# A change to a kernel

A Trainium2 kernel in raw Bass. Each change is traced through the code before it is run; then its result is given, and at the end why.

## The inputs

From the reference program:

~~~python
kernel_name = 'mk_gnn_resnorm_d1_gnn_r8_7d9113'
_drawn_inputs = setup_inputs
def setup_inputs(seed: int=0):
    np.random.seed(seed)
    _w = jnp.asarray
    def _rec_inputs():
        import jax
        import jax.numpy as jnp
        _gk = jax.random.key(seed)
        x = -0.000202 + 1 * jax.random.normal(jax.random.fold_in(_gk, 1), (6250, 128), jnp.float32)
        src = jax.random.randint(jax.random.fold_in(_gk, 2), (100000,), 0, 6250, jnp.int32)
        dst = jax.random.randint(jax.random.fold_in(_gk, 3), (100000,), 0, 6250, jnp.int32)
        _o = jnp.argsort(dst, stable=True)
        src = src[_o]
        dst = dst[_o]
        edge_attr_10 = 0.000254407 + 0.99978 * jax.random.normal(jax.random.fold_in(_gk, 11), (100000, 10), jnp.float32)
        return (x, src, dst, edge_attr_10)
    x, src, dst, edge_attr_10 = _rec_inputs()
    def _L0_gnn_setup():
        import jax, jax.numpy as jnp
        import numpy as np
        N_NODES = 6250
        N_EDGES = 100000
        NODE_DIM = 128
        EDGE_DIM = 10
        IN_DIM = 2 * NODE_DIM + EDGE_DIM
        BN_EPS = 1e-05
        key = jax.random.key(seed)
        ks = jax.random.split(key, 8)
        h = jax.random.normal(ks[0], (N_NODES, NODE_DIM), dtype=jnp.float32)
        edge_index = jax.random.randint(ks[1], (2, N_EDGES), 0, N_NODES, dtype=jnp.int64)
        edge_feat = jax.random.normal(ks[2], (N_EDGES, EDGE_DIM), dtype=jnp.float32)
        scale = 1.0 / np.sqrt(IN_DIM)
        gate_w = jax.random.normal(ks[3], (IN_DIM, NODE_DIM), dtype=jnp.float32) * scale
        gate_b = jax.random.normal(ks[4], (NODE_DIM,), dtype=jnp.float32) * scale
        cand_w = jax.random.normal(ks[5], (IN_DIM, NODE_DIM), dtype=jnp.float32) * scale
        cand_b = jax.random.normal(ks[6], (NODE_DIM,), dtype=jnp.float32) * scale
        bn_gamma = jnp.ones((NODE_DIM,), dtype=jnp.float32)
        bn_beta = jnp.zeros((NODE_DIM,), dtype=jnp.float32)
        return {'h': h, 'edge_index': edge_index, 'edge_feat': edge_feat, 'gate_w': gate_w, 'gate_b': gate_b, 'cand_w': cand_w, 'cand_b': cand_b, 'bn_gamma': bn_gamma, 'bn_beta': bn_beta}
    _L0_gnn_all = _L0_gnn_setup()
    _L0_gnn_in = {k: v for k, v in _L0_gnn_all.items() if k in ('gate_w', 'gate_b', 'cand_w', 'cand_b', 'bn_gamma', 'bn_beta')}
    del _L0_gnn_all
    return {'x': x, 'src': src, 'dst': dst, 'edge_attr_10': edge_attr_10, 'L0_gnn_gate_w': _L0_gnn_in['gate_w'], 'L0_gnn_gate_b': _L0_gnn_in['gate_b'], 'L0_gnn_cand_w': _L0_gnn_in['cand_w'], 'L0_gnn_cand_b': _L0_gnn_in['cand_b'], 'L0_gnn_bn_gamma': _L0_gnn_in['bn_gamma'], 'L0_gnn_bn_beta': _L0_gnn_in['bn_beta']}
def setup_inputs(seed=0):
    import zlib
    import numpy as np
    out = dict(_drawn_inputs(seed))
    spreads = {'L0_gnn_bn_gamma': (1.0, 0.2), 'L0_gnn_bn_beta': (0.0, 0.1)}
    factors = {'L0_gnn_gate_b': 8.0, 'L0_gnn_cand_b': 8.0}
    for name, (base, spread) in spreads.items():
        noise = np.random.default_rng([zlib.crc32(name.encode()), seed]).standard_normal(out[name].shape)
        drawn = base * np.exp(spread * noise) if base else spread * noise
        out[name] = jnp.asarray(drawn.astype(out[name].dtype))
    for name, factor in factors.items():
        out[name] = (out[name] * factor).astype(out[name].dtype)
    return out
~~~

## The kernel

This version passes the check below. Parts that the changes do not touch are left out, as marked.

~~~python
from contextlib import ExitStack
import concourse.bass as bass
from concourse import mybir
P = 128
ALU = mybir.AluOpType
ACT = mybir.ActivationFunctionType
F32 = mybir.dt.float32
BF16 = mybir.dt.bfloat16
I32 = mybir.dt.int32
U32 = mybir.dt.uint32
AX_X = mybir.AxisListType.X
BN_EPS = 1e-5
LN_EPS = 1e-5
def gnn_kernel(nc, x, src, dst, edge_attr, gate_w, gate_b, cand_w, cand_b, gamma, beta, out):
    N, D = x.shape
    E, A = edge_attr.shape
    D2 = 2 * D
    NB = -(-N // P)
    LAST = N - (NB - 1) * P
    assert D == P and NB % 2 == 1 and NB % 7 == 0
    CH = 17
    EP = -(-E // (P * 2 * CH)) * 2 * CH
    TAIL = E - (P - 1) * EP
    assert 0 < TAIL <= EP
    STAGES = EP // CH
    STAGES1 = 8
    COLS = [(0, STAGES1 * CH), (STAGES1 * CH, EP)]
    EARLY = NB - (STAGES - STAGES1)
    assert STAGES % 2 == 0 and STAGES1 % 2 == 0 and EARLY >= 4
    K = 6 * A
    LO = K // 2
    DST = LO + 1
    REC = DST + 1
    KB = K + 3
    G = 4
    RING = 4
    OHR = 8
    tiles = (E + NB * (P - 1)) // P
    GROUPS = -(-tiles // (G * OHR)) * OHR
    T = GROUPS * G
    ITERS = GROUPS // OHR
    GROWS = G * P
    SPARE = T * P
    assert EP - TAIL <= P
    GH = G.bit_length() - 1
    FILL = 8
    FROWS = T // FILL
    NCH = 7
    CB = NB // NCH
    CW = CB * D
    PE_BLOCKS = 16
    PE_SQUARES = 24
    LN_LAG = 5
    ACT_OUT = 5
    with ExitStack() as ctx:
        def sb(name, shape, dt=F32):
            return ctx.enter_context(nc.sbuf_tensor(name, shape, dt))
        def psum(name, shape, dt=F32):
            return ctx.enter_context(nc.psum_tensor(name, shape, dt))
        def sem(name):
            return ctx.enter_context(nc.semaphore(name))
        records = nc.dram_tensor("records", [SPARE + GROWS * P // G, REC], F32, kind="Internal").ap()
        dst_table = nc.dram_tensor("dst_table", [NB * P, D2], F32, kind="Internal").ap()
        ident = sb("ident", [P, P])
        below = sb("below", [P, P])
        upto = sb("upto", [P, P])
        ones = sb("ones", [P, P])
        node_iota = sb("node_iota", [P, P])
        tile_iota = sb("tile_iota", [NB, T])
        w_src = sb("w_src", [P, D2])
        w_dst = sb("w_dst", [P, D2])
        w_edge = sb("w_edge", [A + 1, D2])
        w_parts = sb("w_parts", [A + 1, 3, D2], BF16)
        w_stack = sb("w_stack", [KB, D2], BF16)
        ident_bf = sb("ident_bf", [P, P], BF16)
        minus_ident = sb("minus_ident", [P, P], BF16)
        gamma_row = sb("gamma_row", [1, D2])
        gb = sb("gb", [P, D2])
        ranking = sb("ranking", [P, 7 * EP])
        def rank_buf(k, dt=F32):
            return ranking[:, k * EP:(k + 1) * EP] if dt is F32 else ranking[:, k * EP:(k + 1) * EP].bitcast(dt)
        src_i, dst_i, lo_i, row_i = (rank_buf(k, I32) for k in range(4))
        lo_f, pos, spare = (rank_buf(k) for k in (4, 5, 6))
# ... lines 84 to 92 left out
        tile_block = sb("tile_block", [1, GROUPS, G])
        BITS = (NB - 1).bit_length()
        assert BITS * G <= 24
        packed = sb("packed", [1, GROUPS])
        group_blocks = sb("group_blocks", [1, GROUPS], I32)
        stage = sb("stage", [P, 2, CH, REC])
        stage_row = sb("stage_row", [P, 2, CH], I32)
        x_in = sb("x_in", [P, RING, D])
        x_t = sb("x_t", [P, 2, D])
        src_parts = sb("src_parts", [P, NB * 3 * D2], BF16)
        dst_out = sb("dst_out", [P, RING, D2])
        shared = sb("shared", [P, EP * A])
        attr = shared[:, :].rearrange("p (t a) -> p t a", a=A)
        rec = sb("rec", [P, RING, G, REC])
        assert RING * G * D2 + G * P <= 7 * EP
        hot_t = ranking[:, 7 * EP - G * P:].bitcast(BF16).rearrange("p (b n) -> p b n", b=2)
        dst_rows = ranking[:, 0:RING * G * D2].rearrange("p (r j d) -> p r j d", r=RING, j=G)
        hot = sb("hot", [P, OHR, G * P])
        assert FROWS * REC + 2 * D2 <= OHR * G * P
        fill = hot[:, :, :].rearrange("p u n -> p (u n)")[:, 0:FROWS * REC].rearrange("p (r c) -> p r c", c=REC)
        src_rest = hot[:, :, :].rearrange("p u n -> p (u n)")[:, OHR * G * P - 2 * D2:].rearrange("p (b d) -> p b d", b=2)
        attr_t = sb("attr_t", [KB, 2, G * P], BF16)
        GW = G * D2
        z = shared[:, 0:2 * GW].rearrange("p (s w) -> p s w", s=2)
        neg = shared[:, 2 * GW:4 * GW].rearrange("p (s w) -> p s w", s=2)
        parts = shared[:, 4 * GW:6 * GW].rearrange("p (s w) -> p s w", s=2)
        message = shared[:, 6 * GW:7 * GW].rearrange("p (s w) -> p s w", s=2)
        assert 7 * GW <= EP * A
# ... lines 121 to 125 left out
        BUF = (0, 1, 0, 1, 0, 1, 2)
# ... lines 127 to 140 left out
        z_ps = psum("z_ps", [P, 2, GW])
        hot_ps = psum("hot_ps", [P, G * P])
        attr_ps = psum("attr_ps", [P, G * P])
        sum_ps = psum("sum_ps", [P, 2, G * D])
        def src_ps(b):
            return z_ps[:, b, 0:D2]
        def dst_ps(b):
            return z_ps[:, b, 512:512 + D2]
        def src_part(nb, k):
            return src_parts[:, bass.ds(nb * (3 * D2) + k * D2, D2)]
        S = {}
        def mk(*names):
            for n in names:
                S[n] = sem(n)
            return [S[n] for n in names]
        (src_loaded, dst_loaded, attr_loaded, weights_loaded, consts_ready, gate_turned) = mk(
            "src_loaded", "dst_loaded", "attr_loaded", "weights_loaded", "consts_ready", "gate_turned")
        (cleared, src_split, counted, rows_ready, base_ps, base_step) = mk(
            "cleared", "src_split", "counted", "rows_ready", "base_ps", "base_step")
# ... lines 160 to 162 left out
        x_loaded = [sem(f"x_loaded{i}") for i in range(RING)]
        dst_stored = [sem(f"dst_stored{i}") for i in range(RING)]
        late_x_loaded = [sem(f"late_x_loaded{i}") for i in range(2)]
        late_dst_stored = [sem(f"late_dst_stored{i}") for i in range(2)]
        (x_turned, x_t_ready, maps_done, src_read, dst_read, rest_ready, middle_ready, low_ready) = mk(
            "x_turned", "x_t_ready", "maps_done", "src_read", "dst_read", "rest_ready", "middle_ready", "low_ready")
        (eq_done, scan_done, placed, idents_ready, w_split, w_stacked, attr_ps_ready, parts_staged) = mk(
            "eq_done", "scan_done", "placed", "idents_ready", "w_split", "w_stacked", "attr_ps_ready", "parts_staged")
        rec_loaded = [sem(f"rec_loaded{i}") for i in range(RING)]
        gathered = [sem(f"gathered{i}") for i in range(RING)]
        (hot_ready, turned, hot_t_ready, z_done, z_added, logs_ready, parts_ready, gate_ready,
         message_ready, summed, agg_added) = mk(
            "hot_ready", "turned", "hot_t_ready", "z_done", "z_added", "logs_ready", "parts_ready",
            "gate_ready", "message_ready", "summed", "agg_added")
# ... lines 177 to 191 left out
        def after(eng, semaphore, value):
            if not isinstance(value, int) or value > 0:
                eng.wait_ge(semaphore, value)
        U = OHR
        def steps(eng, lag, step, count=GROUPS, peeled=1):
            for it in range(peeled):
                for u in range(U):
                    step(it * U, u)
            if peeled < count // U:
                with eng.Fori(peeled, count // U) as it:
                    for u in range(U):
                        step(it * U, u)
            for u in range(count % U + lag):
                step(count - count % U, u)
        def live(base, u, lag, count=GROUPS):
            return not isinstance(base, int) or 0 <= base + u - lag < count
        def fills(base, u, lag, inc):
            return base * (inc // RING) + ((u - lag) // RING + 1) * inc
        def blocks_of(engine, g):
            word = nc.values_load(group_blocks[0:1, bass.ds(g, 1)], engines=(engine,), min_val=0, max_val=(1 << BITS * G) - 1,
                                  skip_runtime_bounds_check_because="each block was capped before they were packed")
            return [((word >> (BITS * j)) & ((1 << BITS) - 1)).with_bounds(min_val=0, max_val=NB - 1) for j in range(G)]
        block = ctx.enter_context(nc.Block())
        @block.sync
        def _(sp):
            sp.wait_ge(cleared, 1)
            sp.dma_start(src_i[0:P - 1, :], src[0:(P - 1) * EP].rearrange("(p t) -> p t", t=EP)).then_inc(src_loaded, 16)
            sp.dma_start(src_i[P - 1:P, 0:TAIL], src[(P - 1) * EP:E].rearrange("(p t) -> p t", p=1)).then_inc(src_loaded, 16)
            def load_block(base, u):
                nb, r = base + u, u % RING
                after(sp, x_turned, nb - RING + 1)
                sp.dma_start(x_in[:, r, :], x[bass.ds(nb * P, P), :]).then_inc(x_loaded[r], 16)
            def store_block(base, u):
                nb, r = base + u - 6, (u - 6) % RING
                sp.wait_ge(dst_read, nb + 1)
                sp.dma_start(dst_table[bass.ds(nb * P, P), :], dst_out[:, r, :]).then_inc(dst_stored[r], 16)
            def blocks_step(base, u):
                if live(base, u, 0, EARLY):
                    load_block(base, u)
                if live(base, u, 6, EARLY):
                    store_block(base, u)
                if base == 0 and u == 5:
                    sp.wait_ge(cleared, 4)
                    sp.dma_start(shared[0:P - 1, :], edge_attr[0:(P - 1) * EP, :].rearrange("(p t) a -> p (t a)", t=EP)).then_inc(attr_loaded, 16)
                    sp.dma_start(shared[P - 1:P, 0:TAIL * A], edge_attr[(P - 1) * EP:E, :].rearrange("(p t) a -> p (t a)", p=1)).then_inc(attr_loaded, 16)
                    sp.dma_start(dst_i[0:P - 1, :], dst[0:(P - 1) * EP].rearrange("(p t) -> p t", t=EP)).then_inc(dst_loaded, 16)
                    sp.dma_start(dst_i[P - 1:P, 0:TAIL], dst[(P - 1) * EP:E].rearrange("(p t) -> p t", p=1)).then_inc(dst_loaded, 16)
            steps(sp, 6, blocks_step, EARLY)
            sp.wait_ge(w_split, 5)
            for n, k in enumerate((0, 1, 2, 0, 1, 0)):
                sp.dma_start(w_stack[n * A:(n + 1) * A, :], w_parts[0:A, k, :]).then_inc(w_stacked, 16)
            for k in range(3):
                sp.dma_start(w_stack[K + k:K + k + 1, :], w_parts[A:A + 1, k, :]).then_inc(w_stacked, 16)
            def late_load(i, h, rows=P):
                nb = i * 2 + (EARLY + h)
                sp.wait_ge(x_turned, nb - 1)
                sp.dma_start(x_in[0:rows, h, :], x[bass.ds(nb * P, rows), :]).then_inc(late_x_loaded[h], 16)
            def late_store(i, h):
                nb = i * 2 + (EARLY + h)
                sp.wait_ge(dst_read, nb + 1)
                sp.dma_start(dst_table[bass.ds(nb * P, P), :], dst_out[:, h, :]).then_inc(late_dst_stored[h], 16)
            LATE = (NB - EARLY) // 2
# ... lines 254 to 268 left out
            def load_records(base, u):
                g, r = base + u, u % RING
                after(sp, z_added, g - RING + 1)
                sp.dma_start(rec[:, r, :, :].rearrange("p j c -> p (j c)"),
                             rec_in[bass.ds(g, 1)].rearrange("g p w -> (g p) w")).then_inc(rec_loaded[r], 16)
# ... lines 274 to 287 left out
        def _(pool):
            pool.iota(node_iota[:, :], pattern=[[1, P]], base=0, channel_multiplier=0,
                      allow_small_or_imprecise_dtypes=True).then_inc(consts_ready, 1)
            pool.iota(tile_iota[:, :], pattern=[[1, T]], base=0, channel_multiplier=0,
                      allow_small_or_imprecise_dtypes=True).then_inc(consts_ready, 1)
            pool.iota(pos[:, :], pattern=[[1, EP]], base=SPARE - TAIL, channel_multiplier=0,
                      allow_small_or_imprecise_dtypes=True).then_inc(consts_ready, 1)
            pool.memset(ones[:, :], 1.0).then_inc(consts_ready, 1)
            pool.memset(attr_t[:, :, :], 1.0).then_inc(consts_ready, 1)
            pool.wait_ge(consts_ready, 5)
            pool.affine_select(out=ident[:, :], in_=ones[:, :], compare_op=ALU.is_equal, fill=0.0, base=0,
                               pattern=[[-1, P]], channel_multiplier=1).then_inc(consts_ready, 1)
            pool.affine_select(out=below[:, :], in_=ones[:, :], compare_op=ALU.is_gt, fill=0.0, base=0,
                               pattern=[[1, P]], channel_multiplier=-1).then_inc(consts_ready, 1)
            pool.affine_select(out=upto[:, :], in_=ones[:, :], compare_op=ALU.is_ge, fill=0.0, base=0,
                               pattern=[[1, P]], channel_multiplier=-1).then_inc(consts_ready, 1)
            pool.wait_ge(gate_turned, 3)
            pool.tensor_copy(w_parts[:, 0, :], w_edge[:, :]).then_inc(w_split, 1)
            pool.wait_ge(w_split, 1)
            pool.tensor_tensor(w_edge[:, :], w_edge[:, :], w_parts[:, 0, :], ALU.subtract).then_inc(w_split, 1)
            pool.wait_ge(w_split, 2)
            pool.tensor_copy(w_parts[:, 1, :], w_edge[:, :]).then_inc(w_split, 1)
            pool.wait_ge(w_split, 3)
            pool.tensor_tensor(w_edge[:, :], w_edge[:, :], w_parts[:, 1, :], ALU.subtract).then_inc(w_split, 1)
            pool.wait_ge(w_split, 4)
            pool.tensor_copy(w_parts[:, 2, :], w_edge[:, :]).then_inc(w_split, 1)
            def split_table(base, u):
                s = base + u
                if live(base, u, 2, EARLY):
                    pool.wait_ge(src_read, s - 1)
                    pool.tensor_tensor(src_rest[:, u % 2, :], src_rest[:, u % 2, :], src_part(s - 2, 0), ALU.subtract).then_inc(rest_ready, 1)
                if live(base, u, 3, EARLY):
                    pool.wait_ge(middle_ready, s - 2)
                    pool.tensor_tensor(src_part(s - 3, 2), src_rest[:, (u - 3) % 2, :], src_part(s - 3, 1), ALU.subtract).then_inc(low_ready, 1)
            steps(pool, 3, split_table, EARLY)
            pool.wait_ge(filled, 16 * FILL)
            with pool.Fori(0, STAGES // 2) as i:
                for h in range(2):
                    pool.wait_ge(parts_staged, i * 6 + (h * 3 + 3))
                    pool.sem_inc(taken_up, 1)
                    for c in range(CH):
                        pool.indirect_dma_start(
                            out=records, out_offset=bass.IndirectOffsetOnAxis(ap=stage_row[:, h, c:c + 1], axis=0),
                            in_=stage[:, h, c, :], in_offset=None).then_inc(scattered[h], 16)
            def gather(g, r, it):
                pool.wait_ge(rec_loaded[r], it)
                pool.sem_inc(taken_up, 1)
                for j in range(G):
                    pool.indirect_dma_start(
                        out=dst_rows[:, r, j, :], out_offset=None, in_=dst_table,
                        in_offset=bass.IndirectOffsetOnAxis(ap=rec[:, r, j, DST:DST + 1].bitcast(I32), axis=0),
                    ).then_inc(gathered[r], 16)
# ... lines 340 to 346 left out
            def chunk(a, c):
                return a[:, c * CW:(c + 1) * CW]
            def node_scales(c):
                nodes = slice(c * CB, (c + 1) * CB)
                pool.wait_ge(mv_ready, 2 * c + 2)
                pool.wait_ge(f_rstd, 2 * c + 2)
                newton_step(pool, nc.gpsimd, node_rstd[:, nodes], node_var[:, nodes], node_newton[:, nodes], node_newton_done, 4 * c)
                pool.tensor_tensor(node_shift[:, nodes], node_mv[:, nodes, 0], node_rstd[:, nodes], ALU.mult).then_inc(node_product, 1)
                pool.wait_ge(node_product, c + 1)
                pool.tensor_scalar(node_shift[:, nodes], node_shift[:, nodes], -1.0, None, ALU.mult).then_inc(f_shift, 1)
            pool.wait_ge(xs_loaded, 32)
            pool.wait_ge(gb_ready, 1)
            for c in range(NCH):
                pool.tensor_tensor(chunk(x_beta, c).rearrange("p (b d) -> p b d", d=D), chunk(xs, c).rearrange("p (b d) -> p b d", d=D),
                                   gb[:, D:D2].unsqueeze(1).to_broadcast([P, CB, D]), ALU.add).then_inc(x_beta_ready, 1)
            for c in range(NCH):
                pool.wait_ge(f_log, c + 1)
# ... lines 364 to 369 left out
        def _(act):
            for k, (w, b) in enumerate(((gate_w, gate_b), (cand_w, cand_b))):
                cols = slice(k * D, (k + 1) * D)
                act.dma_start(w_src[:, cols], w[0:D, :]).then_inc(weights_loaded, 16)
                act.dma_start(w_dst[:, cols], w[D:2 * D, :]).then_inc(weights_loaded, 16)
                act.dma_start(w_edge[0:A, cols], w[2 * D:2 * D + A, :]).then_inc(weights_loaded, 16)
                act.dma_start(w_edge[A:A + 1, cols], b.rearrange("(a d) -> a d", a=1)).then_inc(weights_loaded, 16)
            act.dma_start(gamma_row[:, 0:D], gamma.rearrange("(a d) -> a d", a=1)).then_inc(weights_loaded, 16)
            act.dma_start(gamma_row[:, D:D2], beta.rearrange("(a d) -> a d", a=1)).then_inc(weights_loaded, 16)
            act.wait_ge(weights_loaded, 160)
            for w in (w_src, w_dst, w_edge):
                nc.scalar.activation(w[:, 0:D], w[:, 0:D], ACT.Copy, scale=-1.0).then_inc(gate_turned, 1)
            act.wait_ge(cleared, 3)
            rec_fill = records[0:SPARE, :].rearrange("(i p r) c -> i p (r c)", p=P, r=FROWS)
            for i in range(FILL):
                act.dma_start(rec_fill[i], fill[:, :, :].rearrange("p r c -> p (r c)")).then_inc(filled, 16)
            def evacuate(base, u):
                s = base + u
                if live(base, u, 0, EARLY):
                    b = u % 2
                    act.wait_ge(x_turned, s + 1)
                    after(act, maps_done, s - 1)
                    nc.scalar.copy(x_t[:, b, :], sum_ps[:, b, 0:P]).then_inc(x_t_ready, 1)
                if live(base, u, 2, EARLY):
                    nb, b, r = s - 2, u % 2, (u - 2) % RING
                    act.wait_ge(maps_done, s - 1)
                    after(act, low_ready, s - 3)
                    nc.scalar.copy(src_rest[:, b, :], src_ps(b))
                    nc.scalar.copy(src_part(nb, 0), src_ps(b)).then_inc(src_read, 1)
                    if live(base, u, 2 + RING, EARLY + RING):
                        act.wait_ge(dst_stored[r], fills(base, u, 2 + RING, 16))
                    nc.scalar.copy(dst_out[:, r, :], dst_ps(b)).then_inc(dst_read, 1)
                if live(base, u, 3, EARLY):
                    act.wait_ge(rest_ready, s - 2)
                    nc.scalar.copy(src_part(s - 3, 1), src_rest[:, (u - 3) % 2, :]).then_inc(middle_ready, 1)
            steps(act, 3, evacuate, EARLY)
            act.wait_ge(dst_loaded, 32)
            stage_bf = stage[:, :, :, :].bitcast(BF16)
            def stage_columns(t0, h, i):
                after(act, scattered[h], i * (16 * CH))
                cols = bass.ds(t0, CH)
                def part(first, copies, value):
                    act.wait_ge(attr_ps_ready, value)
                    nc.scalar.copy(stage_bf[:, h, :, first * A:(first + copies) * A].rearrange("p t (k a) -> p t k a", a=A),
                                   (attr_ps, hot_ps)[h][:, 0:CH * A].rearrange("p (t a) -> p t a", a=A).unsqueeze(2)
                                   .to_broadcast([P, CH, copies, A])).then_inc(parts_staged, 1)
                part(0, 3, i * 6 + (3 * h + 1))
                nc.scalar.copy(stage[:, h, :, LO:LO + 1].rearrange("p t c -> p (t c)"), lo_f[:, cols])
                nc.scalar.copy(stage[:, h, :, DST:DST + 1].bitcast(I32).rearrange("p t c -> p (t c)"), dst_i[:, cols])
                nc.scalar.copy(stage_row[:, h, :], row_i[:, cols])
                part(3, 2, i * 6 + (3 * h + 2))
                part(5, 1, i * 6 + (3 * h + 3))
            def late_block(i, h, rows=P):
                nb = i * 2 + (EARLY - STAGES1 + h)
                act.wait_ge(x_turned, nb + 1)
                act.wait_ge(maps_done, nb)
                nc.scalar.copy(x_t[:, h, 0:rows], sum_ps[:, h, 0:rows]).then_inc(x_t_ready, 1)
                act.wait_ge(maps_done, nb + 1)
                act.wait_ge(low_ready, nb)
                nc.scalar.copy(src_rest[:, h, :], src_ps(h))
                nc.scalar.copy(src_part(nb, 0), src_ps(h)).then_inc(src_read, 1)
                after(act, late_dst_stored[h], i * 16 - STAGES1 // 2 * 16)
                nc.scalar.copy(dst_out[:, h, :], dst_ps(h)).then_inc(dst_read, 1)
                act.wait_ge(rest_ready, nb + 1)
                nc.scalar.copy(src_part(nb, 1), src_rest[:, h, :]).then_inc(middle_ready, 1)
            act.wait_ge(rows_ready, 1)
            for k in range(STAGES1):
# ... lines 437 to 440 left out
            def later_stages(i, last=P):
                for h in range(2):
                    stage_columns(i * (2 * CH) + h * CH, h, i)
                    late_block(i, h, last if h else P)
# ... lines 445 to 449 left out
            def step(base, u):
                s = base + u
                b = (u - 1) % 2
                def log_part(n, to, source, function, **scaling):
                    if live(base, u, 3):
                        act.wait_ge(*((logs_ready, s * 3 + (n - 9)) if n else (z_added, s - 2)))
                        nc.scalar.activation(to[:, b, :], source[:, b, :], function, **scaling).then_inc(logs_ready, 1)
                if live(base, u, 3):
                    after(act, parts_ready, s - 4)
                log_part(0, neg, z, ACT.Abs)
                if live(base, u, 1):
                    act.wait_ge(turned, s)
                    after(act, z_done, s - 2)
                    nc.scalar.copy(hot_t[:, b, :], hot_ps[:, :])
                log_part(1, neg, neg, ACT.Exp, scale=-1.0)
                if live(base, u, 1):
                    nc.scalar.copy(attr_t[0:K, b, :], attr_ps[0:K, :]).then_inc(hot_t_ready, 1)
                log_part(2, neg, neg, ACT.Ln, bias=1.0)
                if live(base, u, 4):
                    b = (u - 4) % 2
                    act.wait_ge(parts_ready, s - 3)
                    gate = parts[:, b, :].rearrange("p (j d) -> p j d", d=D2)[:, :, 0:D]
                    nc.scalar.activation(gate, gate, ACT.Exp, scale=-1.0).then_inc(gate_ready, 1)
# ... lines 473 to 508 left out
        def _(dve):
            v = nc.vector
            v.memset(src_i[96:P, TAIL:EP], NB * P).then_inc(cleared, 1)
            v.memset(dst_i[96:P, TAIL:EP], 0).then_inc(cleared, 1)
            v.memset(fill[:, :, :], 0.0).then_inc(nstep, 1)
            dve.wait_ge(nstep, 1)
            v.memset(fill[:, :, LO:LO + 1], -1.0).then_inc(cleared, 1)
            v.memset(shared[96:P, TAIL * A:EP * A], 0.0).then_inc(cleared, 1)
            dve.wait_ge(src_loaded, 32)
            v.tensor_scalar(row_i[:, :], src_i[:, :], 7, None, ALU.logical_shift_right).then_inc(src_split, 1)
            dve.wait_ge(src_split, 1)
            v.tensor_copy(hi_f[:, :], row_i[:, :]).then_inc(src_split, 1)
            dve.wait_ge(src_split, 2)
            dve.wait_ge(consts_ready, 8)
            def count_seven(b0):
                for k in range(7):
                    b = b0 + k
                    after(dve, counted, b - 1 if k else b)
                    v.tensor_scalar(eqb[:, BUF[k], :], hi_f[:, :], node_iota[:, bass.ds(b, 1)], 0.0, ALU.is_equal, ALU.add,
                                    accum_out=count[:, bass.ds(b, 1)]).then_inc(counted, 1)
# ... lines 529 to 531 left out
            v.tensor_scalar(lo_i[:, :], src_i[:, :], P - 1, None, ALU.bitwise_and).then_inc(src_split, 1)
            v.tensor_copy(ident_bf[:, :], ident[:, :]).then_inc(idents_ready, 1)
            v.tensor_scalar(minus_ident[:, :], ident[:, :], -1.0, None, ALU.mult).then_inc(idents_ready, 1)
            dve.wait_ge(src_split, 3)
            v.tensor_copy(lo_f[:, :], lo_i[:, :]).then_inc(src_split, 1)
            dve.wait_ge(base_ps, 1)
            v.tensor_scalar(total_f[:, :], attr_ps[0:NB, NB:NB + 1], float(P - 1), None, ALU.add).then_inc(base_step, 1)
            dve.wait_ge(base_step, 1)
            v.tensor_copy(total_i[:, :], total_f[:, :]).then_inc(base_step, 1)
# ... lines 541 to 546 left out
            dve.wait_ge(base_ps, 2)
            v.tensor_scalar(first[:, :], attr_ps[:, 256:256 + NB], float(P), -1.0, ALU.mult, ALU.add).then_inc(base_step, 1)
            v.tensor_copy(block_end[:, :], attr_ps[0:NB, 256 + NB:257 + NB]).then_inc(base_step, 1)
            dve.wait_ge(base_step, 7)
# ... lines 551 to 555 left out
                def equal(b, k):
                    v.tensor_scalar(eq[:, k, t0:t1], hi_f[:, t0:t1], node_iota[:, bass.ds(b, 1)], None,
                                    ALU.is_equal).then_inc(eq_done, 1)
# ... lines 559 to 611 left out
            def step(base, u):
                s = base + u
                if live(base, u, 7):
                    at = blocks_of(mybir.EngineType.DVE, s - 7)
                def add_sum(j):
                    if live(base, u, 7):
                        if j == 0:
                            dve.wait_ge(summed, s - 6)
                        else:
                            dve.wait_ge(agg_added, (s - 7) * G + j)
                        part = agg[:, bass.ds(at[j] * D, D)]
                        v.tensor_tensor(part, part, sum_ps[:, (u - 7) % 2, j * D:(j + 1) * D], ALU.add).then_inc(agg_added, 1)
                if live(base, u, 3):
                    r, b = (u - 3) % RING, (u - 3) % 2
                    dve.wait_ge(gathered[r], fills(base, u, 3, 16 * G))
                    dve.wait_ge(z_done, s - 2)
                    after(dve, parts_ready, s - 4)
                    v.tensor_tensor(z[:, b, :], z_ps[:, b, :], dst_rows[:, r, :, :].rearrange("p j d -> p (j d)"),
                                    ALU.add).then_inc(z_added, 1)
                if live(base, u, 7):
                    after(dve, agg_added, (s - 7) * G)
                add_sum(0)
                if live(base, u, 0):
                    r = u % RING
                    dve.wait_ge(rec_loaded[r], fills(base, u, 0, 16))
                    after(dve, summed, s - OHR + 1)
                    v.tensor_tensor(hot[:, u, :].rearrange("p (j n) -> p j n", n=P),
                                    node_iota[:, :].unsqueeze(1).to_broadcast([P, G, P]),
                                    rec[:, r, :, LO:LO + 1].to_broadcast([P, G, P]), ALU.is_equal).then_inc(hot_ready, 1)
                add_sum(1)
                if live(base, u, 4):
                    b = (u - 4) % 2
                    dve.wait_ge(logs_ready, s * 3 - 9)
                    after(dve, message_ready, s - 5)
                    v.scalar_tensor_tensor(out=parts[:, b, :], in0=z[:, b, :], scalar=0.0, in1=neg[:, b, :], op0=ALU.max,
                                           op1=ALU.add).then_inc(parts_ready, 1)
                add_sum(2)
                if live(base, u, 5):
                    b = (u - 5) % 2
                    dve.wait_ge(gate_ready, s - 4)
                    after(dve, summed, s - 6)
                    halves = parts[:, b, :].rearrange("p (j d) -> p j d", d=D2)
                    v.tensor_tensor(message[:, b, :].rearrange("p (j d) -> p j d", d=D), halves[:, :, 0:D],
                                    halves[:, :, D:D2], ALU.mult).then_inc(message_ready, 1)
                add_sum(3)
            steps(dve, 7, step)
            def blocks(a, c):
                return a[:, c * CW:(c + 1) * CW].rearrange("p (b d) -> p b d", d=D)
            def over_blocks(a, b0, b1):
                return a[:, b0 * D:b1 * D].rearrange("p (b d) -> p d b", d=D)
            def every_block(a):
                return a.unsqueeze(1).to_broadcast([P, CB, D])
# ... lines 664 to 716 left out
        def _(pe):
            def tables(base, u):
                s = base + u
                if live(base, u, 0, EARLY):
                    r, b = u % RING, u % 2
                    pe.wait_ge(x_loaded[r], fills(base, u, 0, 16))
                    after(pe, x_t_ready, s - 1)
                    pe.transpose(sum_ps[:, b, 0:P], x_in[:, r, :], ident[:, :]).then_inc(x_turned, 1)
                if live(base, u, 1, EARLY):
                    b = (u - 1) % 2
                    pe.wait_ge(x_t_ready, s)
                    after(pe, src_read, s - 2)
                    after(pe, dst_read, s - 2)
                    pe.matmul(src_ps(b), x_t[:, b, :], w_src[:, :], start=True, stop=True)
                    pe.matmul(dst_ps(b), x_t[:, b, :], w_dst[:, :], start=True, stop=True).then_inc(maps_done, 1)
            def ranks_start():
                pe.wait_ge(counted, NB)
                pe.matmul(attr_ps[:, 0:NB], below[:, :], count[:, :], start=True, stop=True)
                pe.matmul(attr_ps[0:NB, NB:NB + 1], count[:, :], ones[:, 0:1], start=True, stop=True).then_inc(base_ps, 1)
                pe.wait_ge(base_step, 5)
                pe.matmul(attr_ps[:, 256:256 + NB], ones[0:NB, :], tiles_below[:, :], start=True, stop=True)
                pe.matmul(attr_ps[0:NB, 256 + NB:257 + NB], upto[0:NB, 0:NB], block_tiles[:, :], start=True, stop=True).then_inc(base_ps, 1)
            def early_tables(base, u):
                if base == 0 and u == RING:
                    ranks_start()
                tables(base, u)
            pe.wait_ge(consts_ready, 8)
            pe.wait_ge(weights_loaded, 160)
            pe.wait_ge(gate_turned, 3)
            steps(pe, 1, early_tables, EARLY)
            pe.wait_ge(base_step, 9)
            pe.wait_ge(x_t_ready, EARLY)
            for k in range(2):
                mm = pe.matmul(sum_ps[0:1, k, 0:T // 2], ones[0:NB, 0:1], begun[:, k * (T // 2):(k + 1) * (T // 2)],
                               start=True, stop=True)
            mm.then_inc(base_ps, 1)
            stage_bf = stage[:, :, :, :].bitcast(BF16)
            def split_columns(h, i):
                to = (attr_ps, hot_ps)[h][:, 0:CH * A]
                for k in range(3):
                    if k:
                        pe.wait_ge(parts_staged, i * 6 + (h * 3 + k))
                    else:
                        after(pe, parts_staged, i * 6 + (h * 3 - 3))
                    mm = pe.matmul(to, ident[:, :], shared[:, bass.ds(i * (2 * CH * A) + h * CH * A, CH * A)], start=True,
                                   stop=k == 0)
                    for n in range(k):
                        mm = pe.matmul(to, minus_ident[:, :], stage_bf[:, h, :, 3 * n * A:(3 * n + 1) * A], start=False,
                                       stop=n == k - 1)
                    mm.then_inc(attr_ps_ready, 1)
            def late_tables(i, h, rows=P):
                nb = i * 2 + (EARLY - STAGES1 + h)
                pe.wait_ge(late_x_loaded[h], i * 16 - (STAGES1 // 2 - 1) * 16)
                pe.transpose(sum_ps[:, h, 0:rows], x_in[0:rows, h, :], ident[0:rows, 0:rows]).then_inc(x_turned, 1)
                pe.wait_ge(x_t_ready, nb + 1)
                pe.wait_ge(src_read, nb)
                pe.wait_ge(dst_read, nb)
                pe.matmul(src_ps(h), x_t[:, h, :], w_src[:, :], start=True, stop=True)
                pe.matmul(dst_ps(h), x_t[:, h, :], w_dst[:, :], start=True, stop=True).then_inc(maps_done, 1)
            pe.wait_ge(idents_ready, 2)
            pe.wait_ge(attr_loaded, 32)
            for k in range(STAGES1):
                split_columns(k % 2, k // 2)
            pe.wait_ge(tile_blocks_ready, 1)
            pe.matmul(sum_ps[:, 0, 0:D2], ones[0:1, :], gamma_row[:, :], start=True, stop=True).then_inc(gb_ps, 1)
            pe.wait_ge(gb_ready, 1)
            def later_stages(i, last=P):
                for h in range(2):
                    split_columns(h, i)
                    late_tables(i, h, last if h else P)
            with pe.Fori(STAGES1 // 2, STAGES // 2 - 1) as i:
                later_stages(i)
            later_stages(STAGES // 2 - 1, LAST)
            pe.wait_ge(low_ready, NB)
            pe.wait_ge(w_stacked, 144)
            def step(base, u):
                s = base + u
                if live(base, u, 2):
                    at = blocks_of(mybir.EngineType.PE, s - 2)
                if live(base, u, 1):
                    pe.wait_ge(hot_ready, s)
                    after(pe, hot_t_ready, s - 1)
                    for j in range(G):
                        pe.transpose(hot_ps[:, j * P:(j + 1) * P], hot[:, (u - 1) % OHR, j * P:(j + 1) * P], ident[:, :])
                        mm = pe.matmul(attr_ps[0:K, j * P:(j + 1) * P], rec[:, (u - 1) % RING, j, 0:LO].bitcast(BF16), ident_bf[:, :],
                                       start=True, stop=True)
                    mm.then_inc(turned, 1)
                if live(base, u, 2):
                    b = (u - 2) % 2
                    pe.wait_ge(hot_t_ready, s - 1)
                    after(pe, z_added, s - 3)
                    for j in range(G):
                        to = z_ps[:, b, j * D2:(j + 1) * D2]
                        pe.matmul(to, attr_t[:, b, j * P:(j + 1) * P], w_stack[:, :], start=True, stop=False)
                        for k in range(3):
                            mm = pe.matmul(to, hot_t[:, b, j * P:(j + 1) * P],
                                           src_parts[:, bass.ds(at[j] * (3 * D2) + k * D2, D2)], start=False, stop=k == 2)
                    mm.then_inc(z_done, 1)
                if live(base, u, 6):
                    pe.wait_ge(message_ready, s - 5)
                    after(pe, agg_added, (s - 7) * G)
                    o, b = (u - 6) % OHR, (u - 6) % 2
                    for j in range(G):
                        mm = pe.matmul(sum_ps[:, b, j * D:(j + 1) * D], hot[:, o, j * P:(j + 1) * P],
                                       message[:, b, j * D:(j + 1) * D], start=True, stop=True)
                    mm.then_inc(summed, 1)
            steps(pe, 6, step)
            def node_sums(a, blocks, to, chunk_ready=None):
                for c in range(blocks // G):
                    if chunk_ready is not None:
                        pe.wait_ge(chunk_ready, -(-(c + 1) * G // CB))
                    pe.matmul(to, ones[:, :], a[:, c * G * D:(c + 1) * G * D], start=c == 0, stop=False)
            pe.wait_ge(agg_added, T)
            node_sums(agg, PE_BLOCKS, sum_ps[:, 0, :])
            pe.wait_ge(part_sum, 1)
            pe.matmul(sum_ps[:, 0, 0:D], ones[:, :], rstd[:, :], start=False, stop=True).then_inc(col_sum, 1)
            node_sums(sq, PE_SQUARES, sum_ps[:, 1, :], squared)
            pe.wait_ge(squared, NCH)
            pe.matmul(sum_ps[:, 1, 0:D], ones[0:LAST, :], sq[0:LAST, (NB - 1) * D:NB * D], start=False, stop=False)
            pe.wait_ge(part_sq, 1)
            pe.matmul(sum_ps[:, 1, 0:D], ones[:, :], mean[:, :], start=False, stop=True).then_inc(sq_sum, 1)
_INS = ['x', 'src', 'dst', 'edge_attr_10', 'L0_gnn_gate_w', 'L0_gnn_gate_b', 'L0_gnn_cand_w', 'L0_gnn_cand_b',
        'L0_gnn_bn_gamma', 'L0_gnn_bn_beta']
def kernel(**inputs):
# ... lines 841 to 846 left out
    for name in _INS:
        a = _np.ascontiguousarray(inputs[name])
        arrays[f"in_{name}_dram"] = a
        args.append(nc.dram_tensor(f"in_{name}_dram", a.shape, _mybir.dt.from_np(a.dtype), kind="ExternalInput").ap())
    shape = tuple(inputs['x'].shape)
    args.append(nc.dram_tensor("out_0_dram", shape, _mybir.dt.float32, kind="ExternalOutput").ap())
# ... lines 853 to 856 left out
~~~

## The check

Each version is built for the chip and then run in the instruction-level simulator with its race detector on. The run must end, and the outputs must be finite and agree with the reference within bounds. A version can fail by a data race, a semaphore race, a deadlock, NaN or inf, wrong values, a read of memory that it has not written, or a refusal by the build. The simulator fills memory that was never written with NaN and refuses most reads of bytes that still belong to an earlier tile. The race detector takes semaphore waits and drains, with what follows from them, as order. Queue order serves between TensorE's matmuls and transposes, except in the row-tile case below; on another engine it does not order a compute instruction's write after an earlier compute instruction's read, whatever the distance. It also counts as data races, when nothing orders them, two engines on one PSUM bank and 32-partition quadrant, reads included; two matmuls from different row tiles of one tiling mode into one bank and quadrant; and two Pool instructions in which different Q7 cores both read or both write the same 16 partitions, the cores being counted from each operand's start partition. A wait on an engine's compute instruction covers its earlier compute instructions. Most reads of SBUF or PSUM bytes last written under another tensor's name are refused, padding included.

## Change 1, to the kernel above

~~~diff
--- before.py
+++ after.py
@@ -28,10 +28,11 @@
     EARLY = NB - (STAGES - STAGES1)
     assert STAGES % 2 == 0 and STAGES1 % 2 == 0 and EARLY >= 4
     K = 6 * A
-    LO = K // 2
-    DST = LO + 1
-    REC = DST + 1
-    KB = K + 3
+    LO = K
+    KR = K + 4
+    DST = KR // 2 - 1
+    REC = KR // 2
+    assert 2 * KR == P and N < 1 << 14
     G = 4
     RING = 4
     OHR = 8
@@ -69,9 +70,10 @@
         tile_iota = sb("tile_iota", [NB, T])
         w_src = sb("w_src", [P, D2])
         w_dst = sb("w_dst", [P, D2])
-        w_edge = sb("w_edge", [A + 1, D2])
-        w_parts = sb("w_parts", [A + 1, 3, D2], BF16)
-        w_stack = sb("w_stack", [KB, D2], BF16)
+        w_edge = sb("w_edge", [A, D2])
+        bias_row = sb("bias_row", [1, D2])
+        w_parts = sb("w_parts", [A, 3, D2], BF16)
+        w_stack = sb("w_stack", [P, D2], BF16)
         ident_bf = sb("ident_bf", [P, P], BF16)
         minus_ident = sb("minus_ident", [P, P], BF16)
         gamma_row = sb("gamma_row", [1, D2])
@@ -96,6 +98,7 @@
         packed = sb("packed", [1, GROUPS])
         group_blocks = sb("group_blocks", [1, GROUPS], I32)
         stage = sb("stage", [P, 2, CH, REC])
+        stage_bf = stage[:, :, :, :].bitcast(BF16)
         stage_row = sb("stage_row", [P, 2, CH], I32)
         x_in = sb("x_in", [P, RING, D])
         x_t = sb("x_t", [P, 2, D])
@@ -104,6 +107,7 @@
         shared = sb("shared", [P, EP * A])
         attr = shared[:, :].rearrange("p (t a) -> p t a", a=A)
         rec = sb("rec", [P, RING, G, REC])
+        rec_bf = rec[:, :, :, :].bitcast(BF16)
         assert RING * G * D2 + G * P <= 7 * EP
         hot_t = ranking[:, 7 * EP - G * P:].bitcast(BF16).rearrange("p (b n) -> p b n", b=2)
         dst_rows = ranking[:, 0:RING * G * D2].rearrange("p (r j d) -> p r j d", r=RING, j=G)
@@ -111,7 +115,7 @@
         assert FROWS * REC + 2 * D2 <= OHR * G * P
         fill = hot[:, :, :].rearrange("p u n -> p (u n)")[:, 0:FROWS * REC].rearrange("p (r c) -> p r c", c=REC)
         src_rest = hot[:, :, :].rearrange("p u n -> p (u n)")[:, OHR * G * P - 2 * D2:].rearrange("p (b d) -> p b d", b=2)
-        attr_t = sb("attr_t", [KB, 2, G * P], BF16)
+        attr_t = sb("attr_t", [P, 2, G // 2 * P], BF16)
         GW = G * D2
         z = shared[:, 0:2 * GW].rearrange("p (s w) -> p s w", s=2)
         neg = shared[:, 2 * GW:4 * GW].rearrange("p (s w) -> p s w", s=2)
@@ -166,8 +170,8 @@
         late_dst_stored = [sem(f"late_dst_stored{i}") for i in range(2)]
         (x_turned, x_t_ready, maps_done, src_read, dst_read, rest_ready, middle_ready, low_ready) = mk(
             "x_turned", "x_t_ready", "maps_done", "src_read", "dst_read", "rest_ready", "middle_ready", "low_ready")
-        (eq_done, scan_done, placed, idents_ready, w_split, w_stacked, attr_ps_ready, parts_staged) = mk(
-            "eq_done", "scan_done", "placed", "idents_ready", "w_split", "w_stacked", "attr_ps_ready", "parts_staged")
+        (eq_done, scan_done, placed, idents_ready, w_cleared, w_split, w_stacked, attr_ps_ready, parts_staged) = mk(
+            "eq_done", "scan_done", "placed", "idents_ready", "w_cleared", "w_split", "w_stacked", "attr_ps_ready", "parts_staged")
         rec_loaded = [sem(f"rec_loaded{i}") for i in range(RING)]
         gathered = [sem(f"gathered{i}") for i in range(RING)]
         (hot_ready, turned, hot_t_ready, z_done, z_added, logs_ready, parts_ready, gate_ready,
@@ -237,11 +241,11 @@
                     sp.dma_start(dst_i[0:P - 1, :], dst[0:(P - 1) * EP].rearrange("(p t) -> p t", t=EP)).then_inc(dst_loaded, 16)
                     sp.dma_start(dst_i[P - 1:P, 0:TAIL], dst[(P - 1) * EP:E].rearrange("(p t) -> p t", p=1)).then_inc(dst_loaded, 16)
             steps(sp, 6, blocks_step, EARLY)
+            sp.wait_ge(w_cleared, 1)
             sp.wait_ge(w_split, 5)
-            for n, k in enumerate((0, 1, 2, 0, 1, 0)):
-                sp.dma_start(w_stack[n * A:(n + 1) * A, :], w_parts[0:A, k, :]).then_inc(w_stacked, 16)
-            for k in range(3):
-                sp.dma_start(w_stack[K + k:K + k + 1, :], w_parts[A:A + 1, k, :]).then_inc(w_stacked, 16)
+            for row in (0, KR):
+                for n, k in enumerate((0, 1, 2, 0, 1, 0)):
+                    sp.dma_start(w_stack[row + n * A:row + (n + 1) * A, :], w_parts[0:A, k, :]).then_inc(w_stacked, 16)
             def late_load(i, h, rows=P):
                 nb = i * 2 + (EARLY + h)
                 sp.wait_ge(x_turned, nb - 1)
@@ -293,7 +297,8 @@
             pool.iota(pos[:, :], pattern=[[1, EP]], base=SPARE - TAIL, channel_multiplier=0,
                       allow_small_or_imprecise_dtypes=True).then_inc(consts_ready, 1)
             pool.memset(ones[:, :], 1.0).then_inc(consts_ready, 1)
-            pool.memset(attr_t[:, :, :], 1.0).then_inc(consts_ready, 1)
+            pool.memset(stage_bf[:, :, :, LO + 1:LO + 2], 0.0).then_inc(consts_ready, 1)
+            pool.memset(w_stack[:, :], 0.0).then_inc(w_cleared, 1)
             pool.wait_ge(consts_ready, 5)
             pool.affine_select(out=ident[:, :], in_=ones[:, :], compare_op=ALU.is_equal, fill=0.0, base=0,
                                pattern=[[-1, P]], channel_multiplier=1).then_inc(consts_ready, 1)
@@ -301,7 +306,7 @@
                                pattern=[[1, P]], channel_multiplier=-1).then_inc(consts_ready, 1)
             pool.affine_select(out=upto[:, :], in_=ones[:, :], compare_op=ALU.is_ge, fill=0.0, base=0,
                                pattern=[[1, P]], channel_multiplier=-1).then_inc(consts_ready, 1)
-            pool.wait_ge(gate_turned, 3)
+            pool.wait_ge(gate_turned, 4)
             pool.tensor_copy(w_parts[:, 0, :], w_edge[:, :]).then_inc(w_split, 1)
             pool.wait_ge(w_split, 1)
             pool.tensor_tensor(w_edge[:, :], w_edge[:, :], w_parts[:, 0, :], ALU.subtract).then_inc(w_split, 1)
@@ -373,11 +378,11 @@
                 act.dma_start(w_src[:, cols], w[0:D, :]).then_inc(weights_loaded, 16)
                 act.dma_start(w_dst[:, cols], w[D:2 * D, :]).then_inc(weights_loaded, 16)
                 act.dma_start(w_edge[0:A, cols], w[2 * D:2 * D + A, :]).then_inc(weights_loaded, 16)
-                act.dma_start(w_edge[A:A + 1, cols], b.rearrange("(a d) -> a d", a=1)).then_inc(weights_loaded, 16)
+                act.dma_start(bias_row[:, cols], b.rearrange("(a d) -> a d", a=1)).then_inc(weights_loaded, 16)
             act.dma_start(gamma_row[:, 0:D], gamma.rearrange("(a d) -> a d", a=1)).then_inc(weights_loaded, 16)
             act.dma_start(gamma_row[:, D:D2], beta.rearrange("(a d) -> a d", a=1)).then_inc(weights_loaded, 16)
             act.wait_ge(weights_loaded, 160)
-            for w in (w_src, w_dst, w_edge):
+            for w in (w_src, w_dst, w_edge, bias_row):
                 nc.scalar.activation(w[:, 0:D], w[:, 0:D], ACT.Copy, scale=-1.0).then_inc(gate_turned, 1)
             act.wait_ge(cleared, 3)
             rec_fill = records[0:SPARE, :].rearrange("(i p r) c -> i p (r c)", p=P, r=FROWS)
@@ -404,7 +409,6 @@
                     nc.scalar.copy(src_part(s - 3, 1), src_rest[:, (u - 3) % 2, :]).then_inc(middle_ready, 1)
             steps(act, 3, evacuate, EARLY)
             act.wait_ge(dst_loaded, 32)
-            stage_bf = stage[:, :, :, :].bitcast(BF16)
             def stage_columns(t0, h, i):
                 after(act, scattered[h], i * (16 * CH))
                 cols = bass.ds(t0, CH)
@@ -414,7 +418,7 @@
                                    (attr_ps, hot_ps)[h][:, 0:CH * A].rearrange("p (t a) -> p t a", a=A).unsqueeze(2)
                                    .to_broadcast([P, CH, copies, A])).then_inc(parts_staged, 1)
                 part(0, 3, i * 6 + (3 * h + 1))
-                nc.scalar.copy(stage[:, h, :, LO:LO + 1].rearrange("p t c -> p (t c)"), lo_f[:, cols])
+                nc.scalar.copy(stage_bf[:, h, :, LO:LO + 1].rearrange("p t c -> p (t c)"), lo_f[:, cols])
                 nc.scalar.copy(stage[:, h, :, DST:DST + 1].bitcast(I32).rearrange("p t c -> p (t c)"), dst_i[:, cols])
                 nc.scalar.copy(stage_row[:, h, :], row_i[:, cols])
                 part(3, 2, i * 6 + (3 * h + 2))
@@ -463,7 +467,7 @@
                     nc.scalar.copy(hot_t[:, b, :], hot_ps[:, :])
                 log_part(1, neg, neg, ACT.Exp, scale=-1.0)
                 if live(base, u, 1):
-                    nc.scalar.copy(attr_t[0:K, b, :], attr_ps[0:K, :]).then_inc(hot_t_ready, 1)
+                    nc.scalar.copy(attr_t[:, b, :], attr_ps[:, 0:G // 2 * P]).then_inc(hot_t_ready, 1)
                 log_part(2, neg, neg, ACT.Ln, bias=1.0)
                 if live(base, u, 4):
                     b = (u - 4) % 2
@@ -512,7 +516,7 @@
             v.memset(dst_i[96:P, TAIL:EP], 0).then_inc(cleared, 1)
             v.memset(fill[:, :, :], 0.0).then_inc(nstep, 1)
             dve.wait_ge(nstep, 1)
-            v.memset(fill[:, :, LO:LO + 1], -1.0).then_inc(cleared, 1)
+            v.memset(fill.bitcast(BF16)[:, :, LO:LO + 1], -1.0).then_inc(cleared, 1)
             v.memset(shared[96:P, TAIL * A:EP * A], 0.0).then_inc(cleared, 1)
             dve.wait_ge(src_loaded, 32)
             v.tensor_scalar(row_i[:, :], src_i[:, :], 7, None, ALU.logical_shift_right).then_inc(src_split, 1)
@@ -637,7 +641,7 @@
                     after(dve, summed, s - OHR + 1)
                     v.tensor_tensor(hot[:, u, :].rearrange("p (j n) -> p j n", n=P),
                                     node_iota[:, :].unsqueeze(1).to_broadcast([P, G, P]),
-                                    rec[:, r, :, LO:LO + 1].to_broadcast([P, G, P]), ALU.is_equal).then_inc(hot_ready, 1)
+                                    rec_bf[:, r, :, LO:LO + 1].to_broadcast([P, G, P]), ALU.is_equal).then_inc(hot_ready, 1)
                 add_sum(1)
                 if live(base, u, 4):
                     b = (u - 4) % 2
@@ -727,7 +731,8 @@
                     pe.wait_ge(x_t_ready, s)
                     after(pe, src_read, s - 2)
                     after(pe, dst_read, s - 2)
-                    pe.matmul(src_ps(b), x_t[:, b, :], w_src[:, :], start=True, stop=True)
+                    pe.matmul(src_ps(b), x_t[:, b, :], w_src[:, :], start=True, stop=False)
+                    pe.matmul(src_ps(b), ones[0:1, :], bias_row[:, :], start=False, stop=True)
                     pe.matmul(dst_ps(b), x_t[:, b, :], w_dst[:, :], start=True, stop=True).then_inc(maps_done, 1)
             def ranks_start():
                 pe.wait_ge(counted, NB)
@@ -742,7 +747,7 @@
                 tables(base, u)
             pe.wait_ge(consts_ready, 8)
             pe.wait_ge(weights_loaded, 160)
-            pe.wait_ge(gate_turned, 3)
+            pe.wait_ge(gate_turned, 4)
             steps(pe, 1, early_tables, EARLY)
             pe.wait_ge(base_step, 9)
             pe.wait_ge(x_t_ready, EARLY)
@@ -750,7 +755,6 @@
                 mm = pe.matmul(sum_ps[0:1, k, 0:T // 2], ones[0:NB, 0:1], begun[:, k * (T // 2):(k + 1) * (T // 2)],
                                start=True, stop=True)
             mm.then_inc(base_ps, 1)
-            stage_bf = stage[:, :, :, :].bitcast(BF16)
             def split_columns(h, i):
                 to = (attr_ps, hot_ps)[h][:, 0:CH * A]
                 for k in range(3):
@@ -771,7 +775,8 @@
                 pe.wait_ge(x_t_ready, nb + 1)
                 pe.wait_ge(src_read, nb)
                 pe.wait_ge(dst_read, nb)
-                pe.matmul(src_ps(h), x_t[:, h, :], w_src[:, :], start=True, stop=True)
+                pe.matmul(src_ps(h), x_t[:, h, :], w_src[:, :], start=True, stop=False)
+                pe.matmul(src_ps(h), ones[0:1, :], bias_row[:, :], start=False, stop=True)
                 pe.matmul(dst_ps(h), x_t[:, h, :], w_dst[:, :], start=True, stop=True).then_inc(maps_done, 1)
             pe.wait_ge(idents_ready, 2)
             pe.wait_ge(attr_loaded, 32)
@@ -788,7 +793,7 @@
                 later_stages(i)
             later_stages(STAGES // 2 - 1, LAST)
             pe.wait_ge(low_ready, NB)
-            pe.wait_ge(w_stacked, 144)
+            pe.wait_ge(w_stacked, 192)
             def step(base, u):
                 s = base + u
                 if live(base, u, 2):
@@ -798,7 +803,8 @@
                     after(pe, hot_t_ready, s - 1)
                     for j in range(G):
                         pe.transpose(hot_ps[:, j * P:(j + 1) * P], hot[:, (u - 1) % OHR, j * P:(j + 1) * P], ident[:, :])
-                        mm = pe.matmul(attr_ps[0:K, j * P:(j + 1) * P], rec[:, (u - 1) % RING, j, 0:LO].bitcast(BF16), ident_bf[:, :],
+                    for k in range(G // 2):
+                        mm = pe.matmul(attr_ps[:, k * P:(k + 1) * P], rec_bf[:, (u - 1) % RING, 2 * k:2 * k + 2, :].rearrange("p j v -> p (j v)"), ident_bf[:, :],
                                        start=True, stop=True)
                     mm.then_inc(turned, 1)
                 if live(base, u, 2):
@@ -807,7 +813,8 @@
                     after(pe, z_added, s - 3)
                     for j in range(G):
                         to = z_ps[:, b, j * D2:(j + 1) * D2]
-                        pe.matmul(to, attr_t[:, b, j * P:(j + 1) * P], w_stack[:, :], start=True, stop=False)
+                        rows = slice(j % 2 * KR, (j % 2 + 1) * KR)
+                        pe.matmul(to, attr_t[rows, b, j // 2 * P:(j // 2 + 1) * P], w_stack[rows, :], start=True, stop=False)
                         for k in range(3):
                             mm = pe.matmul(to, hot_t[:, b, j * P:(j + 1) * P],
                                            src_parts[:, bass.ds(at[j] * (3 * D2) + k * D2, D2)], start=False, stop=k == 2)
~~~

### Trace

1. Hunks in order.
- Constants: K=60, LO=60 (counted in bf16), KR=64, DST=31, REC=32; KB goes.
- Tensors: `w_edge` and `w_parts` lose the bias row, `bias_row` [1,256] is new, and `w_stack` is [128,256].
- Global views `stage_bf` and `rec_bf`; `attr_t` is [128,2,256].
- Semaphore `w_cleared`; twelve w_stack DMAs on SP.
- Pool: the attr_t memset becomes a memset of stage slot 61, plus a w_stack memset; gate_turned goes to 4.
- ACT: bias DMA into bias_row, a fourth negation, lo stored as bf16, attr_t copied from `attr_ps[:, 0:256]`.
- DVE: fill marker and hot comparison read or write bf16 slot 60.
- PE: bias matmuls into src_ps, paired attribute transposes, attribute matmuls on row halves, w_stacked 192.

2. Record layout. Before: LO=30, DST=31, REC=32 words. Now a record has 64 bf16 values: 0–59 parts, 60 lo, 61 zero, and 62–63 the int32 dst in word 31. REC and DST keep their values, so the printed record strides and fill size (104·32=3328 words) stay. lo is 0..127 or -1, exact in bf16.

3. Is slot 61 always written before the scatter reads it? `pool.memset(stage_bf[:, :, :, LO + 1:LO + 2], 0.0)` carries the fifth consts_ready increment, and Pool then runs `pool.wait_ge(consts_ready, 5)`. The scatters come later on Pool, so this order is by semaphore. ACT writes only slots 0–60 and word 31, and never 61, so the zero lasts through both stage halves. For unfilled rows, `v.memset(fill[:, :, :], 0.0)` covers everything, nstep is waited on, and -1 is put in slot 60. Every byte is written.

4. consts_ready still totals 8: three iotas, ones, stage memset, three selects. The w_stack memset increments only w_cleared, once. SP does `sp.wait_ge(w_cleared, 1)`, and Pool reaches that memset without waiting on anything, so no cycle appears. The DMAs write rows 0–59 and 64–123; rows 60–63 and 124–127 keep Pool's zeros. PE waits for 12·16=192, which also carries the memset through SP.

5. Weights: four DMAs for each of two k, plus two, make ten, or 160. ACT negates four tensors, hence gate_turned 4; both Pool and PE wait for 4. bias_row's two halves are loaded under its own name before the wait at 160. PE reads bias_row after gate_turned 4 and ones after consts_ready 8.

6. Does the bias accumulate? `src_ps(b)` is 256 fp32 columns of one bank. The x_t matmul now has start=True, stop=False; the bias matmul with K=1, M=128, N=256 has start=False, so it adds to columns whose bits were just set. dst_ps sits 512 columns on, in another bank. maps_done is on the later dst matmul and covers both. The gate half of bias_row is negated like that of w_src. src_parts is then split in three from the sum, so each real edge gets its bias once through the one-hot row. Padding records have lo=-1, an all-zero hot row, and contribute nothing. The late path has the same pair for the remaining blocks.

7. Paired transposes. For k=0, `rec_bf[:, slot, 0:2, :]` merges to 128 contiguous bf16; multiplied with ident_bf it gives attr_ps[0:128, 0:128], with j=0 on rows 0–63 and j=1 on 64–127. k=1 fills columns 128–255. ACT copies exactly 256 columns into attr_t. The consumer takes rows `j%2*64` and columns `j//2*128`: j=3 reads rows 64–127, columns 128–255. These agree.

8. Can slots 60–63 spoil z? They multiply zero rows, so only inf or NaN would matter. dst is below 6250 = 0x186A, so its low half read as bf16 is tiny and finite; its high half is 0. lo is finite. All products are zero.

9. Reuse of attr_ps and attr_t. PE waits hot_t_ready s-1 before rewriting hot_ps and attr_ps; ACT increments it on the last copy. ACT waits z_done s-2 before overwriting an attr_t half. At s=1 there is nothing earlier; at s=100 slot b was last read by group 97, whose z_done is 98, the awaited value; the last group follows the same arithmetic. No two engines share the bank.

10. Row tiles. The attribute matmul for j=0 uses partitions 0–63, and j=1 uses 64–127: different row tiles of a 64-row mode. z_ps gives each j 1 KiB, so j=0 and j=1 share a bank and all quadrants. The Trainium skill's PSUM page says row tiles may not access one bank at the same time, and its TensorE page says different row groups can run concurrently. Are these two ever adjacent? After j=0's matmul come three `hot_t` matmuls with K=128, which occupy all rows, and only then j=1's. The full-array matmuls are in another mode and overlap both halves; queue order orders tile 0 → full array → tile 64. j=2 and j=3 repeat this in the next bank. The old K=63 matmul already mixed with K=128 ones in this bank. The separation is three whole matmuls; a detector that compared the pair without following order through them would object. This is the residual doubt.

11. Legality. attr_t[64:128] and w_stack[64:128] both start at partition 64 with K=64, and both are bf16. start=True for j=1 clears bits of the whole bank, but j=0's group is already finished. The K=1 bias matmul is at row 0, with K=128 neighbours at row 0.

12. DVE hot: fp32 iota against a bf16 broadcast with shape [P,4,128]; the rec_loaded wait is unchanged. The lo copy into stage precedes the part that increments parts_staged for the third time, so the scatter sees it. SBUF: attr_t loses 1024 bytes per partition and bias_row adds 1024; w_stack keeps 512 bytes.

13. Removed: the ones rows of attr_t and their bias rows in w_parts, with no printed reader left. The left-out lines are not relied on.

14. Weighing: no certain fault was found. The riskiest access is the pair of row tiles sharing a z_ps bank, closed by the three K=128 matmuls `src_parts[:, bass.ds(at[j] * (3 * D2) + k * D2, D2)]` between them. The forecast is a pass, with a data race as the likeliest alternative.

Verdict before the run: it passes the check (chance of passing: 72 in 100).

### Result

The version failed with a data race.

~~~text
PsumBankConflict: PSUM bank conflict (core 0): PE WRITE(z_ps) and the earlier PE WRITE(z_ps) both use PSUM bank 0, partitions 0-31, and nothing orders them: the earlier instruction is PE instruction #492 and engine PE is only synchronized with PE instructions through #485. PSUM collision: two Tensor Engine matmuls from different row tiles (stationary operands at SBUF partitions 0 and 64, tiling mode 64x128) write the same PSUM bank quadrant (partitions 0-127 and 0-127) without ordering. The PE array runs different row tiles of one tiling mode concurrently; on trn2 this is NRT error 1004 (PSUM_COLLISION) at 4 or more fp32 columns per matmul and silently wrong sums at 1-2 columns.
Prior Instruction I-3750 :  PE Matmult wait:S[hot_t_ready]>=1 out=[dt.float32@z_ps_set:[[2048, 128], [1, 256]]] in=[dt.bfloat16@w_stack_set:[[256, 64], [1, 256]], dt.bfloat16@attr_t_set:[[512, 64], [1, 128]]] start_tensor_calc=True stop_tensor_calc=False tile_size=(64, 128) tile_position=(0, 0) 
Current Instruction I-3774 :  PE Matmult out=[dt.float32@z_ps_set+256:[[2048, 128], [1, 256]]] in=[dt.bfloat16@w_stack_set+16384:[[256, 64], [1, 256]], dt.bfloat16@attr_t_set+32768:[[512, 64], [1, 128]]] start_tensor_calc=True stop_tensor_calc=False tile_size=(64, 128) tile_position=(64, 0) 
~~~

## Trying a fix

Step 10 names this pair: I-3750 is j=0 at tile (0, 0), I-3774 j=1 at tile (64, 0), both in PSUM bank 0 of `z_ps`; the `hot_t` matmuls between supply no accepted order. A repair must give each row tile its own bank; permuting `z` slots does so without waits.

~~~diff
--- before.py
+++ after.py
@@ -118,4 +118,6 @@
         attr_t = sb("attr_t", [P, 2, G // 2 * P], BF16)
         GW = G * D2
+        def z_slot(j):
+            return j % 2 * (G // 2) + j // 2
         z = shared[:, 0:2 * GW].rearrange("p (s w) -> p s w", s=2)
         neg = shared[:, 2 * GW:4 * GW].rearrange("p (s w) -> p s w", s=2)
@@ -340,5 +342,5 @@
                 for j in range(G):
                     pool.indirect_dma_start(
-                        out=dst_rows[:, r, j, :], out_offset=None, in_=dst_table,
+                        out=dst_rows[:, r, z_slot(j), :], out_offset=None, in_=dst_table,
                         in_offset=bass.IndirectOffsetOnAxis(ap=rec[:, r, j, DST:DST + 1].bitcast(I32), axis=0),
                     ).then_inc(gathered[r], 16)
@@ -813,5 +815,5 @@
                     after(pe, z_added, s - 3)
                     for j in range(G):
-                        to = z_ps[:, b, j * D2:(j + 1) * D2]
+                        to = z_ps[:, b, z_slot(j) * D2:(z_slot(j) + 1) * D2]
                         rows = slice(j % 2 * KR, (j % 2 + 1) * KR)
                         pe.matmul(to, attr_t[rows, b, j // 2 * P:(j // 2 + 1) * P], w_stack[rows, :], start=True, stop=False)
@@ -826,5 +828,5 @@
                     for j in range(G):
                         mm = pe.matmul(sum_ps[:, b, j * D:(j + 1) * D], hot[:, o, j * P:(j + 1) * P],
-                                       message[:, b, j * D:(j + 1) * D], start=True, stop=True)
+                                       message[:, b, z_slot(j) * D:(z_slot(j) + 1) * D], start=True, stop=True)
                     mm.then_inc(summed, 1)
             steps(pe, 6, step)
~~~

Slots become 0, 2, 1, 3: j=0 and j=2 use tile 0 and one bank, j=1 and j=3 use tile 64 and the next. Gathered rows follow the same slots, the elementwise steps keep them, and the final matmul picks each message by its slot, so `agg` gets the same blocks. No space, semaphore or instruction is added. A left-out reader of `dst_rows` or `message`, or a value fault that the conflict hid, remains the risk. Chance of passing: 84 in 100.

The patched version passed the check.

The run confirms that the patched version passes the check; it was not run on a chip. The patch cures the fault: each bank of `z_ps` is written from only one 64-row tile, with no wait added and no part of the change given up. The try's "A repair must give each row tile its own bank" is too strong: a semaphore wait between the two matmuls would also order them.

## Why change 1 failed

The rule is the check's own: "Queue order serves between TensorE's matmuls and transposes, except in the row-tile case below", and that case is "two matmuls from different row tiles of one tiling mode into one bank and quadrant" when nothing orders them. The Trainium skill's PSUM page likewise leaves the synchronisation of two row tiles on one bank to software.

Before the change, the K=63 attribute matmul started at partition 0 for every j, so no second 64-row tile wrote `z_ps`.

On the chip, that page gives error 1004 or silently wrong sums for unsynchronised row tiles. Whether the full-array matmuls between these two would keep them apart there was not tested, so harm to this kernel is open.

The trace in hindsight. Step 10 found the pair and went wrong in "queue order orders tile 0 → full array → tile 64". It assumed that order passes through the K=128 matmuls. The check's exception for row tiles, with no wait between j=0 and j=1 in the printed loop, spoke against that before the run.

The step's remark that the old K=63 matmul mixed with K=128 ones gave no support here, since mixing tiling modes is a different case from two row tiles of one mode. Step 14's claim that the shared bank was "closed by the three K=128 matmuls" is false for the same reason, and step 10 had granted that a detector might not follow order through them. The patched version keeps those matmuls and the row halves and moves only the slots, so that the two tiles no longer meet in a bank.

Step 9's "No two engines share the bank" is false as worded: PE writes `attr_ps` and ACT reads the same bank. The waits on `turned` and `hot_t_ready` keep the two apart there, so it hid no fault. Steps 4 and 5 hold: twelve DMAs make 192, ten make 160, and consts_ready reaches 8.

To carry over. When matmuls of one tiling mode take their operands from different row tiles, check whether two of them write one PSUM bank and quadrant with no order by semaphore waits between them; matmuls on the full array placed between them did not count as order in this check.
